# A change to a kernel

A Trainium2 kernel in raw Bass. Each change is traced through the code before it is run; then its result is given, and at the end why.

## The inputs

From the reference program:

~~~python
kernel_name = 'mk_gnn_preln_d4_gnn_r16_e0aee0'
~~~

The reference program's inputs, by name, type and shape:

~~~text
x: float32 [6250, 16]
src: int32 [206250]
dst: int32 [206250]
edge_attr_16: float32 [206250, 16]
edge_attr_6: float32 [206250, 6]
L0_gnn_W_gcn: float32 [16, 48]
L0_gnn_W1: float32 [48, 32]
L0_gnn_b1: float32 [32]
L0_gnn_W2: float32 [32, 16]
L0_gnn_b2: float32 [16]
L1_gnn_W1: float32 [6, 64]
L1_gnn_b1: float32 [64]
L1_gnn_W2: float32 [64, 256]
L1_gnn_b2: float32 [256]
L1_gnn_bias: float32 [16]
L1_gnn_gamma: float32 [16]
L1_gnn_beta: float32 [16]
L2_gnn_W1: float32 [64, 32]
L2_gnn_b1: float32 [64]
L2_gnn_W2: float32 [16, 64]
L2_gnn_b2: float32 [16]
L3_gnn_W_msg: float32 [16, 256]
L3_gnn_b_msg: float32 [256]
L3_gnn_W_attn: float32 [16, 256]
L3_gnn_b_attn: float32 [256]
~~~

## The kernel

This version passes the check below. Parts that the changes do not touch are left out, as marked.

~~~python
from contextlib import ExitStack
import concourse.bass as bass
from concourse import mybir
from concourse.alu_op_type import AluOpType as ALU
F32 = mybir.dt.float32
BF16 = mybir.dt.bfloat16
F16 = mybir.dt.float16
I32 = mybir.dt.int32
ACT = mybir.ActivationFunctionType
AX = mybir.AxisListType
P = 128
N = 6250
C = -(-N // P)
NP = C * P
E = 206250
L = -(-E // P)
D = 16
J = 26
NB = L // J
QB = 4
LQ = 440
# ... lines 22 to 24 left out
RW = 32
SKIP_QUAD = 1 << 18
NLO = P // D
NHI = NP // NLO
# ... lines 29 to 34 left out
NC = 7
NBLK = 8
GW = 4
NPIECE = 3
GP = 3
JP = J - GP * GW
# ... lines 41 to 45 left out
    def do(self, ins):
        ins.then_inc(self.sem, 1)
        self.n += 1
        return self.n
    def wait(self, n):
        self.eng.wait_ge(self.sem, self.base + n)
    def sync(self):
        self.eng.wait_ge(self.sem, self.base + self.n)
    def to(self, ins):
        self.do(ins)
        self.sync()
# ... lines 57 to 64 left out
def gnn_kernel(nc, a, out):
    ctx = ExitStack()
    def sb(name, shape, dt=F32, c=ctx):
        return c.enter_context(nc.sbuf_tensor(name, shape, dt))
# ... lines 69 to 85 left out
    with ctx:
# ... lines 87 to 95 left out
        same = sb("same", [P, L])
# ... lines 97 to 107 left out
        src_lo = sb("src_lo", [P, L])
        src_hi = sb("src_hi", [P, L])
# ... lines 110 to 119 left out
        through = sb("through", [P, P])
# ... lines 121 to 146 left out
        used, sems = [], ExitStack()
# ... lines 148 to 165 left out
        class At:
            def __init__(self, k, i=None):
                self.k, self.i, self.b = k, i, k % 2
            def of(self, per, more):
                return self.k * per + more if self.i is None else self.i * (2 * per) + (self.k * per + more)
            def half(self, per, more):
                return self.k // 2 * per + more if self.i is None else self.i * per + (self.k // 2 * per + more)
            def cols(self, size=J, more=0):
                return bass.ds(self.of(size, more), size)
            def plus(self, d):
                return At(self.k + d, self.i)
        def walk(e, n, step, ch=None, per=0, head=0, tail=2):
            for k in range(head):
                step(At(k))
            with e.Fori(0, (n - head - tail) // 2) as i:
                if ch:
                    ch.loop(i, 2 * per)
                step(At(head, i))
                step(At(head + 1, i))
            if ch:
                ch.end((n - head - tail) // 2)
            for k in range(n - tail, n):
                step(At(k))
# ... lines 189 to 191 left out
        c, sbl, psl, seml = stage("prep")
        with c:
# ... lines 194 to 208 left out
            JH = J // 2
# ... lines 210 to 544 left out
        c, sbl, psl, seml = stage("gcn")
        with c:
# ... lines 547 to 549 left out
            digits = [sbl(f"digits{b}", [P, J, P + C], BF16) for b in range(2)]
# ... lines 551 to 553 left out
            hot = [sbl(f"hot{q}", [P, NC, GW * P], BF16) for q in range(2)]
            held = [sbl(f"held{q}", [P, GW * P]) for q in range(2)]
            banks = ExitStack()
            pcnt = ps("gcn_cnt", [P, 512], banks)
            pacc = [ps(f"gcn_acc{q}", [P, 512], banks) for q in range(2)]
            psel = [ps(f"gcn_sel{q}", [P, 512], banks) for q in range(2)]
            s_v, s_clear, s_hi, s_lo, s_sq, s_mm, s_deg, s_sqrt, s_hot, s_acc, s_mask, s_sel, s_moved, s_idx = seml(
                "v", "clear", "hi", "lo", "sq", "mm", "deg", "sqrt", "hot", "acc", "mask", "sel", "moved", "idx")
            s_rows, s_got, s_run, s_st, s_kept = (
                seml(f"{n}0", f"{n}1") for n in ("rows", "got", "run", "st", "kept"))
            run_rows = runs[0].rearrange("(p l) f -> p l f", p=P)
            with nc.Block() as block:
                @block.sync
                def _(e):
                    def load_rows(at):
                        cols = bass.ds(at.of(J, JP), J - JP)
# ... lines 570 to 573 left out
                    def step(at):
# ... lines 575 to 597 left out
                def _(e):
# ... lines 599 to 620 left out
                    def ahead(at, g):
                        mask(at, g)
                        nxt, g = (at, g + 2) if g + 2 < GP else (at.plus(1), g + 2 - GP)
                        if nxt.k < NB:
                            chosen(nxt, g)
                    def step(at):
# ... lines 627 to 650 left out
                def _(e):
# ... lines 652 to 655 left out
                    def summed(at, g):
# ... lines 657 to 659 left out
                        for n in range(NC):
                            for part in range(NPIECE):
                                mm = e.matmul(pacc[q][:, :],
# ... lines 663 to 666 left out
                    def picked(at, g):
# ... lines 668 to 670 left out
                        for j in range(GW):
                            mm = e.matmul(psel[q][:, j * D:(j + 1) * D], held[q][:, j * P:(j + 1) * P], pick[:, :],
# ... lines 673 to 678 left out
                    def step(at):
                        nxt = at.plus(1)
# ... lines 681 to 696 left out
                def _(e):
# ... lines 698 to 705 left out
                    def low_digits(at, j0, j1):
                        for j in range(j0, j1):
                            if j == 0:
                                e.wait_ge(s_lo, at.of(1, 0))
                            e.activation(apart2[:, j, :], iota_f[:, :], ACT.Square, scale=-1.0,
                                         bias=src_lo[:, bass.ds(at.of(J, j), 1)]).then_inc(s_sq, 1)
                        if j1 == J:
                            e.wait_ge(s_sq, at.of(J, J))
                            e.wait_ge(s_mm, at.of(1, 1))
                            e.activation(digits[at.b][:, :, 0:P], apart2[:, :, :], ACT.Relu, scale=-1.0,
                                         bias=ones[:, 0:1]).then_inc(s_lo, 1)
                    def step(at):
# ... lines 718 to 729 left out
        c, sbl, psl, seml = stage("quads")
        with c:
# ... lines 732 to 748 left out
            edge_f, left = sbl("edge_f", [P, LQ]), sbl("left", [P, LQ])
# ... lines 750 to 753 left out
            s_v, s_zero, s_zd, s_pool, s_nq, s_cum, s_row, s_put, s_ld, s_thr, s_end, s_sh, s_back = seml(
                "v", "zero", "zd", "pool", "nq", "cum", "row", "put", "ld", "thr", "end", "sh", "back")
            c2, sbl, psl, seml = stage("gcn_nodes")
            with c2:
# ... lines 758 to 765 left out
                s_w, s_wt, s_w01, s_wc, s_a, s_t, s_at, s_u, s_ut, s_o, s_x = seml(
# ... lines 767 to 769 left out
                with nc.Block() as block:
# ... lines 771 to 796 left out
                    def _(e):
# ... lines 798 to 805 left out
                        for n in range(NGR + 2):
                            if n < NGR:
                                lo, hi = groups[n]
                                if n >= 2:
                                    e.wait_ge(s_at, n - 1)
                                for g in range(lo, hi):
                                    mm = e.transpose(pt[n % 2][0:D, (g - lo) * P:(g - lo + 1) * P], agg[:, g, :], ident[:, :])
                                mm.then_inc(s_t, 1)
                            if 1 <= n <= NGR:
                                lo, hi = groups[n - 1]
# ... lines 816 to 822 left out
                            if n >= 2:
                                lo, hi = groups[n - 2]
# ... lines 825 to 827 left out
                                for g in range(lo, hi):
                                    mm = e.matmul(po[n % 2][:, (g - lo) * D:(g - lo + 1) * D],
# ... lines 830 to 846 left out
                    def _(e):
# ... lines 848 to 891 left out
                        for n in range(NGR + 2):
                            if n < NGR:
                                lo, hi = groups[n]
# ... lines 895 to 898 left out
                            if n >= 2:
                                lo, hi = groups[n - 2]
# ... lines 901 to 967 left out
        c, sbl, psl, seml = stage("nnconv")
# ... lines 969 to 973 left out
        JN = J - GN * GW
        NG = -(-J // 4)
        with c:
# ... lines 977 to 982 left out
            msg = [sbl(f"msg{b}", [P, J, D]) for b in range(2)]
            run = [sbl(f"run{b}", [P, J, D]) for b in range(2)]
            key = [sbl(f"key{b}", [P, GN, GW * P], F16) for b in range(2)]
            blk = [sbl(f"blk{b}", [P, GN, GW * P], F16) for b in range(2)]
            hot = [sbl(f"hot{q}", [P, NC, GW * P], BF16) for q in range(2)]
            held = [sbl(f"held{q}", [P, GW * P]) for q in range(2)]
            pick2 = sbl("pick2", [P, 2 * D])
            banks = ExitStack()
            pt = [ps(f"nnconv_t{q}", [P, 512], banks) for q in range(2)]
            pacc = ps("nnconv_acc", [P, 512], banks)
            psel = ps("nnconv_sel", [P, 512], banks)
            pw = [ps(f"nnconv_w{q}", [P, 1024], banks) for q in range(2)]
            s_v, s_w, s_one, s_relu, s_msg, s_hot, s_acc, s_mask, s_sel, s_moved, s_idx = seml(
                "v", "w", "one", "relu", "msg", "hot", "acc", "mask", "sel", "moved", "idx")
            s_t, s_edge = (seml(f"{n}_even", f"{n}_odd") for n in ("t", "edge"))
            s_ef, s_rows, s_got, s_run, s_st, s_kept = (
# ... lines 999 to 1001 left out
            with nc.Block() as block:
                @block.sync
                def _(e):
# ... lines 1005 to 1013 left out
                    def load_ef(at):
                        cols = a["ef6"][:, at.cols(), :].rearrange("k (j t) p -> k t j p", t=2)
                        for t in range(2):
                            e.dma_start(ef[at.b][lane[t], :, :], cols[:, t, :, :]).then_inc(s_ef[at.b], 16)
                    def load_rows(at):
                        cols = bass.ds(at.of(J, JN), J - JN)
# ... lines 1020 to 1023 left out
                    def step(at):
# ... lines 1025 to 1054 left out
                def _(e):
# ... lines 1056 to 1066 left out
                    def matrices(at, g):
# ... lines 1068 to 1071 left out
                        for j in range(2 * g, min(2 * g + 2, JJ)):
                            mm = [e.matmul(to[:, t * 512 + (j - 2 * g) * 256:t * 512 + (j - 2 * g + 1) * 256],
# ... lines 1074 to 1077 left out
                    def summed(at, g):
# ... lines 1079 to 1081 left out
                        for n in range(NC):
                            for part in range(NPIECE):
                                mm = e.matmul(pacc[:, :],
# ... lines 1085 to 1088 left out
                    def picked(at, g):
# ... lines 1090 to 1092 left out
                        for j in range(GW):
                            at_col = q * GW * 2 * D + j * 2 * D
                            mm = e.matmul(psel[:, at_col:at_col + 2 * D], held[q][:, j * P:(j + 1) * P], pick2[:, :],
                                          start=True, stop=True)
                        mm.then_inc(s_sel, 1)
                    def step(at):
                        nxt = at.plus(1)
# ... lines 1100 to 1120 left out
                def _(e):
# ... lines 1122 to 1136 left out
                    def step(at):
# ... lines 1138 to 1152 left out
                def _(e):
# ... lines 1154 to 1171 left out
                    def mask(at, g):
                        q = (at.b * GN + g) % 2
                        e.wait_ge(s_acc, at.of(GN, g + 3))
                        e.wait_ge(s_sel, at.of(GN, g + 1))
                        e.scalar_tensor_tensor(out=held[q][:, :], in0=blk[at.b][:, g, :], scalar=blk_of[:, 0:1],
                                               in1=pacc[:, :], op0=ALU.is_equal, op1=ALU.mult).then_inc(s_mask, 1)
# ... lines 1178 to 1181 left out
                    def times(at, g):
# ... lines 1183 to 1191 left out
                        e.tensor_tensor(prod[g % 3][:, 0:n, :, :].rearrange("p (c t) o i -> p c t o i", t=2), w,
                                        hs[:, :, :, None, :].to_broadcast([P, n // 2, 2, D, D]),
                                        ALU.mult).then_inc(s_msg, 1)
                    def total(at, g):
                        n = min(4 * g + 4, J) - 4 * g
                        e.wait_ge(s_msg, at.of(NG, g + 3))
                        return ch.do(e.tensor_reduce(msg[at.b][:, 4 * g:4 * g + n, :], prod[g % 3][:, 0:n, :, :], AX.X, ALU.add))
                    def step(at):
# ... lines 1200 to 1222 left out
        c, sbl, psl, seml = stage("bn")
        with c:
            bias, gamma, beta = (sbl(n, [P, D]) for n in ("bias", "gamma", "beta"))
            part, mean, std = (sbl(n, [P, D]) for n in ("part", "mean", "std"))
            pm, pv = psl("m"), psl("v")
            s_w, s_v, s_p, s_m, s_std = seml("w", "v", "p", "m", "std")
            def bc_n(t):
                return t[:, None, :].to_broadcast([P, C, D])
            with nc.Block() as block:
                @block.sync
                def _(e):
                    for t, n in ((bias, "bias"), (gamma, "gamma"), (beta, "beta")):
                        e.dma_start(t[:, :], a[f"L1_gnn_{n}"].to_broadcast([P, D])).then_inc(s_w, 16)
                @block.tensor
                def _(e):
                    for k, t in enumerate((pm, pv)):
                        e.wait_ge(s_p, k + 1)
                        e.matmul(t[:, 0:D], ones[:, :], part[:, :], start=True, stop=True).then_inc(s_m, 1)
# ... lines 1241 to 1245 left out
                def _(e):
                    ch = Chain(e, s_v)
# ... lines 1248 to 1250 left out
                    e.wait_ge(s_w, 48)
# ... lines 1252 to 1254 left out
                    ch.do(e.tensor_reduce(part[:, :], tmp[:, :, :].rearrange("p c f -> p f c"), AX.X, ALU.add))
# ... lines 1256 to 1258 left out
                    ch.to(e.tensor_tensor(agg[:, :, :], agg[:, :, :], bc_n(mean), ALU.subtract))
                    ch.to(e.tensor_tensor(tmp[:, :, :], agg[:, :, :], bc_f(real), ALU.mult))
                    ch.to(e.tensor_tensor(tmp[:, :, :], tmp[:, :, :], tmp[:, :, :], ALU.mult))
                    ch.do(e.tensor_reduce(part[:, :], tmp[:, :, :].rearrange("p c f -> p f c"), AX.X, ALU.add))
# ... lines 1263 to 1267 left out
                    ch.to(e.tensor_tensor(agg[:, :, :], agg[:, :, :], bc_n(beta), ALU.add))
                    ch.to(e.tensor_tensor(x[:, :, :], x[:, :, :], agg[:, :, :], ALU.add))
        renew_semaphores()
        norm_and_table(2)
# ... lines 1272 to 1278 stand in the diff
        W = 2 * D + 2
        with c:
            line_at = [sbl(f"line_at{b}", [P, 2, NP2], I32) for b in range(2)]
            line = [sbl(f"line{b}", [P, 2, NP2, 4, RW]) for b in range(2)]
            Wz, W2, b1 = sbl("Wz", [P, 2 * H2]), sbl("W2", [2 * H2, 2 * D]), sbl("b1", [2 * H2, 1])
# ... lines 1284 to 1290 stand in the diff
            heldT = [sbl(f"heldT{b}", [P, T2, J + 1]) for b in range(2)]
            same_h = sbl("same_h", [P, T2, J + 1])
            same_r = sbl("same_r", [P, D, J + 1])
            got = [sbl(f"got{b}", [P, J, W + 2]) for b in range(2)]
            gT = [sbl(f"gT{q}", [P, JH, 2 * D]) for q in range(2)]
# ... lines 1296 to 1298 left out
            dots = sbl("dots", [P, JH, 7])
            cc = sbl("cc", [P, JH, 2])
            first = sbl("first", [P, JH, 2])
            second = sbl("second", [P, JH, 2])
# ... lines 1303 to 1325 stand in the diff
            line_rows = quad_lines.rearrange("(p l) f -> p l f", p=P)
            s_begun, s_got_l, s_got_r, s_st, s_kept = (seml(f"{n}0", f"{n}1") for n in ("begun", "got_l", "got_r", "st", "kept"))
            s_got = (s_got_l, s_got_r)
            start_rows = starts.rearrange("(p l) f -> p l f", p=P)
            run_rows = runs[2].rearrange("(p l) f -> p l f", p=P)
            def pairs(t, at):
                v = t[:, at.cols(2 * QB)]
                return v.rearrange("p (m q) -> p m q", q=QB)[:, :, 0:NP2] if len(v.shape) == 2 else v.rearrange(
                    "p (m q) f -> p m q f", q=QB)[:, :, 0:NP2, :]
            with nc.Block() as block:
                @block.sync
                def _(e):
                    e.wait_ge(s_one, 1)
                    w1, w2 = a["L2_W1T"], a["L2_W2T"]
                    for r0 in range(0, P, 2 * D):
                        d, s = slice(r0, r0 + D), slice(r0 + D, r0 + 2 * D)
                        for t, n in ((Wz[s, 0:H2], w1[0:D, :]), (Wz[d, 0:H2], w1[D:2 * D, :]),
                                     (Wz[d, H2:], w1[0:D, :]), (Wz[s, H2:], w1[D:2 * D, :])):
                            e.dma_start(t, n).then_inc(s_w, 16)
                    for r0 in (0, H2):
                        e.dma_start(b1[r0:r0 + H2, :], a["L2_gnn_b1"].rearrange("k f -> f k")).then_inc(s_w, 16)
                    e.dma_start(W2[0:H2, 0:D], w2).then_inc(s_w, 16)
                    e.dma_start(W2[H2:, D:], w2).then_inc(s_w, 16)
                    e.dma_start(b2.rearrange("k (n f) -> k n f", f=D),
                                a["L2_gnn_b2"][:, None, :].to_broadcast([1, 2 * JH, D])).then_inc(s_w, 16)
                    def load_begun(at):
                        e.dma_start(begun[at.b][:, :, :], start_rows[:, at.cols(), :]).then_inc(s_begun[at.b], 16)
# ... lines 1353 to 1357 left out
                    def step(at):
                        if at.k < NBL:
                            put_lines(at)
                        e.wait_ge(s_out, at.of(1, 1))
                        e.dma_start(run_rows[:, at.cols(), :], run[at.b][:, :, :]).then_inc(s_st[at.b], 16)
                        if at.k < NB - 5:
                            turn_wait(e, s_begT, at.of(1, 4))
# ... lines 1365 to 1370 left out
                    e.wait_ge(s_parts, 1)
                    for part in range(NPIECE):
                        e.dma_start(b2_rows[part:part + 1, :], b2_parts[:, part, :]).then_inc(s_w, 16)
                    for b in range(3):
                        e.wait_ge(s_begT, b + 1)
# ... lines 1376 to 1379 left out
                    e.wait_ge(s_w, 16 * (21 + NPIECE))
                @block.gpsimd
                def _(e):
                    e.iota(number_i[:, :], pattern=[[1, NHI]], base=0, channel_multiplier=0).then_inc(s_pool, 1)
                    e.wait_ge(s_one, 1)
                    def sources(at):
                        if at.k >= 2:
                            turn_wait(e, s_msg, at.of(1, -1))
# ... lines 1388 to 1399 left out
                    def ids_of(at):
                        turn_wait(e, s_ln[at.b], at.half(32 * NP2, 32 * NP2))
                        for m in range(2):
                            ids = line[at.b].bitcast(I32)[:, m, :, :, D + 2]
                            e.tensor_tensor(ids, ids, void_src[:, bass.ds(at.of(2 * QB, m * QB), NP2), :],
                                            ALU.add).then_inc(s_ids_part if m == 0 else s_ids, 1)
                    def step(at):
# ... lines 1407 to 1411 left out
                    walk(e, NB, step, head=2, tail=8)
                @block.tensor
                def _(e):
                    e.wait_ge(s_w, 16 * (21 + NPIECE))
                    e.sem_inc(s_acc, NR)
                    def hidden(at, half):
                        turn_wait(e, s_gT, at.of(2, half + 1))
                        turn_wait(e, s_zc, at.of(4, 2 * half + 4))
                        for t in range(4):
                            rows = slice(t * 2 * D, (t + 1) * 2 * D)
                            e.matmul(pz[:, t * 512:t * 512 + JH * 2 * D], Wz[rows, :],
                                     gT[half].rearrange("p j f -> p (j f)")[rows, :], start=True, stop=True).then_inc(s_z[t], 1)
                    def vectors(at, half, col):
                        if col == 0:
                            turn_wait(e, s_zc, at.of(4, 2 * half + 6))
                            turn_wait(e, s_vc, at.of(2, half + 1))
                            e.matmul(pv[half][:, 0:JH * 2 * D], ones_b[:, :], b2_rows[:, :], start=True, stop=False,
                                     skip_group_check=True)
                        mm = e.matmul(pv[half][:, col * 2 * D:(col + 1) * 2 * D], zT[:, col, :, :].rearrange("p t f -> p (t f)"), W2[:, :],
                                      start=False, stop=False, skip_group_check=True)
                        if col == JH - 1:
                            mm.then_inc(s_used, 1)
                    def phase(at, half, sums=()):
                        sums = list(sums)
                        for q in sums[:4]:
                            add(*q)
                        hidden(at, half)
                        for q in sums[4:8]:
                            add(*q)
                        rest = sums[8:]
                        for col in range(JH):
                            vectors(at, half, col)
                            if col % 2 and rest:
                                add(*rest.pop(0))
                        for q in rest:
                            add(*q)
                    def add(at, j):
                        half, col = divmod(j, JH)
# ... lines 1450 to 1460 stand in the diff
                        if at.k < NB - 1:
                            phase(at.plus(1), 1, first)
                        else:
                            second = first + second
                        if at.k < NB - 2:
                            phase(at.plus(2), 0, second)
# ... lines 1467 to 1469 left out
                    phase(At(0), 0)
                    phase(At(0), 1)
                    phase(At(1), 0)
                    walk(e, NB, step, head=2)
                @block.scalar
                def _(e):
# ... lines 1476 to 1491 stand in the diff
                            if pair == 0 and (at.k > 0 or part > 0):
                                e.wait_ge(s_used, at.of(2, part))
                            e.activation(zT.rearrange("p j t f -> p t j f")[:, 2 * pair:2 * pair + 2, :, :],
# ... lines 1495 to 1502 stand in the diff
                        if at.k > 0:
                            e.wait_ge(s_scan, at.of(1, 0))
                            e.copy(begunT[at.b][:, :, 0], heldT[1 - at.b][:, :, J]).then_inc(s_begT_part, 1)
                        e.copy(same_h[:, :, 1:], same[:, None, at.cols()].to_broadcast([P, T2, J])).then_inc(s_begT_part, 1)
                        e.copy(begunT[at.b][:, :, 1:], begun[at.b].rearrange("p j f -> p f j")).then_inc(s_begT, 1)
                    def held(at):
                        e.wait_ge(s_scan, at.of(1, 1))
                        from_dst = heldT[at.b].rearrange("p f j -> p j f")[:, 1:, :]
                        e.copy(got[at.b][:, :, 0:D], from_dst[:, :, 0:D]).then_inc(s_held, 1)
                        e.copy(got[at.b][:, :, W:W + 1], from_dst[:, :, D:D + 1]).then_inc(s_held_dis, 1)
                    def runs_of(at):
                        if at.k > 0:
                            e.wait_ge(s_run, at.of(1, 0))
                        e.copy(same_r[:, :, 1:], same[:, None, at.cols()].to_broadcast([P, D, J])).then_inc(s_same, 1)
                    def put_out(at):
                        e.wait_ge(s_run, at.of(1, 1))
                        e.wait_ge(s_kept[at.b], at.half(1, 1))
                        e.copy(run[at.b][:, :, :], runT[at.b][:, :, 1:].rearrange("p f j -> p j f")).then_inc(s_out, 1)
                    def step(at):
# ... lines 1522 to 1532 stand in the diff
                    for k in range(2):
                        begins(At(k))
# ... lines 1535 to 1543 stand in the diff
                    ch = Chain(e, s_v)
                    for t in (Wz, W2, pacc[0], pacc[1]):
                        ch.do(e.memset(t[:, :], 0.0))
                    ch.do(e.memset(ones_b[:, :], 1.0))
                    for t in got + [same_h, same_r]:
                        ch.do(e.memset(t[:, :, :], 0.0))
                    ch.do(e.memset(runT[1][:, :, J], 0.0))
                    ch.do(e.memset(begunT[0][:, :, 0], 0.0))
                    e.wait_ge(s_pool, 1)
# ... lines 1553 to 1559 stand in the diff
                        ch.to(e.tensor_scalar(digit, srci[:, cols], NLO - 1, None, ALU.bitwise_and))
                        ch.to(e.tensor_copy(src_lo[:, cols], digit))
                        ch.to(e.tensor_scalar(digit, srci[:, cols], NLO.bit_length() - 1, None, ALU.arith_shift_right))
                        ch.to(e.tensor_copy(src_hi[:, cols], digit))
# ... lines 1564 to 1567 left out
                    e.sem_inc(s_one, 1)
                    e.sem_inc(s_vfree, 2)
                    def fixed(at):
                        e.wait_ge(s_ln[at.b], at.half(32 * NP2, 32 * NP2))
                        for m in range(2):
                            e.tensor_copy(line[at.b][:, m, :, :, D + 1],
                                          void[:, bass.ds(at.of(2 * QB, m * QB), NP2), :]).then_inc(s_mk, 1)
                        if at.k < NBL - 2:
                            e.tensor_copy(line_at[at.b][:, :, :], pairs(edges_of, at.plus(2))).then_inc(s_at, 1)
                    e.wait_ge(s_w, 16 * 21)
                    for part in range(NPIECE):
                        ch.to(e.tensor_copy(b2_parts[:, part, :], b2[:, :]))
                        if part < NPIECE - 1:
                            ch.to(e.tensor_tensor(b2[:, :], b2[:, :], b2_parts[:, part, :], ALU.subtract))
                    e.sem_inc(s_parts, 1)
# ... lines 1583 to 1585 left out
                    def hold(at):
                        e.wait_ge(s_begT, at.of(1, 1))
                        e.wait_ge(s_begT_part, at.of(2, 1))
                        if at.k >= 2:
                            e.wait_ge(s_held, at.of(1, -1))
                            e.wait_ge(s_held_dis, at.of(1, -1))
                        ch.do(e.tensor_tensor_scan(rows(heldT[at.b]), rows(same_h), rows(begunT[at.b]), 0.0, ALU.mult, ALU.add))
                        ch.tell(s_scan)
                    def sums(at):
                        e.wait_ge(s_same, at.of(1, 1))
                        if at.k >= 2:
                            e.wait_ge(s_out, at.of(1, -1))
                        ch.to(e.tensor_copy(msgT[at.b][:, :, 0], runT[1 - at.b][:, :, J]))
                        ch.do(e.tensor_tensor_scan(rows(runT[at.b]), rows(same_r), rows(msgT[at.b]), 0.0, ALU.mult, ALU.add))
                        ch.tell(s_run)
                    def choose(at, j):
                        e.wait_ge(s_acc, at.of(J, j + 1))
                        e.tensor_scalar(hot_hi[(at.b * J + j) % NR][:, :], number[:, :], src_hi[:, bass.ds(at.of(J, j), 1)], None,
                                        ALU.is_equal).then_inc(s_hot, 1)
                    def turned(at, half):
                        if half == 0:
                            e.wait_ge(s_held, at.of(1, 1))
                            e.wait_ge(s_held_dis, at.of(1, 1))
                        e.wait_ge(s_got[half][at.b], at.half(16 * JH, 16 * JH))
                        if at.k > 0:
                            e.wait_ge(s_zc, at.of(4, 2 * half + 2))
                        e.transpose(gT[half][:, :, :], got[at.b][:, half * JH:(half + 1) * JH, 0:2 * D]).then_inc(s_gT, 1)
                    def messages(at, half):
# ... lines 1614 to 1618 left out
                        def both(t):
                            return t[:, :, None, :].to_broadcast(two)
                        def tt(out, in0, in1, op=ALU.mult):
                            return lambda: e.tensor_tensor(out, in0, in1, op)
                        def by_lane(t):
                            at_col = (2 * D, W)[t]
                            return gj[:, :, at_col:at_col + 1].to_broadcast([P, JH, D])
                        uw = dots[:, :, 6]
                        return [
# ... lines 1628 to 1635 left out
                            [tt(second[:, :, :], first[:, :, :], uw[:, :, None].to_broadcast([P, JH, 2]))],
                            [tt(second[:, :, :], dots[:, :, 3:5], second[:, :, :], ALU.subtract)],
                            [tt(second[:, :, 0], second[:, :, 0], cc[:, :, 1]), tt(second[:, :, 1], second[:, :, 1], cc[:, :, 0]),
                             tt(term[:, :, :, :], first[:, :, :, None].to_broadcast(two), V[:, :, :, :])],
                            [tt(mid[:, :, 0, :], xs, term[:, :, 0, :], ALU.subtract),
                             tt(mid[:, :, 1, :], xd, term[:, :, 1, :], ALU.subtract)],
                            [tt(term[:, :, 0, :], second[:, :, 0][:, :, None].to_broadcast([P, JH, D]), w),
                             tt(term[:, :, 1, :], second[:, :, 1][:, :, None].to_broadcast([P, JH, D]), u)],
                            [tt(m, m, term[:, :, :, :], ALU.subtract)],
                            [tt(sent[:, :, :], mid[:, :, 1, :], by_lane(1)),
# ... lines 1646 to 1667 stand in the diff
                        if at.k < NB - 1:
                            if cols:
                                choose(at, cols.pop(0))
                            e.wait_ge(s_vc, nxt.of(2, half + 3))
                            then = nxt.plus(half)
                            levels = messages(nxt, half)
# ... lines 1674 to 1682 stand in the diff
                                    turned(then, 1 - half)
# ... lines 1684 to 1695 stand in the diff
                    def step(at):
                        if at.k < NBL:
                            fixed(at)
                        half_step(at, 0)
# ... lines 1700 to 1702 left out
                            hold(at.plus(3))
                    for b in range(2):
                        hold(At(b))
                    turned(At(0), 0)
# ... lines 1707 to 1713 stand in the diff
            n7 = NHI // 7
            turn = prod.rearrange("p j t f -> p (j t f)")[:, 0:NHI]
            back = zT.rearrange("p j t f -> p (j t f)")[0:n7, 0:7 * P].rearrange("p (t n) -> p t n", t=7)
            with nc.Block() as block:
                @block.vector
                def _(e):
                    ch = Chain(e, s_u)
                    for k in range(2):
                        ch.do(e.tensor_copy(turn[:, k * HH:(k + 1) * HH], pacc[k][:, 0:HH]))
# ... lines 1723 to 1728 left out
                def _(e):
                    e.wait_ge(s_u, 2)
                    for t in range(7):
                        mm = e.transpose(pz[0:n7, t * P:(t + 1) * P], turn[:, t * n7:(t + 1) * n7], ident[:, :])
                    mm.then_inc(s_t, 1)
# ... lines 1734 to 1740 left out
            banks.close()
            node_sums(2, run[1][:, J - 1, :])
# ... lines 1743 to 1754 left out
        c, sbl, psl, seml = stage("attn")
        CH = D * D
        E4 = 4 * QB
        with c:
            banks = ExitStack()
# ... lines 1760 to 1767 left out
            X = sb("attn_X", [P, QB, 4, 2 * CH], c=banks)
# ... lines 1769 to 1772 left out
            s_w, s_v, s_one, s_turn, s_ef, s_t, s_prod, s_quad, s_taken, s_sub, s_e, s_x, s_state = seml(
# ... lines 1774 to 1780 left out
            with nc.Block() as block:
                @block.sync
                def _(e):
                    e.wait_ge(s_one, 1)
                    for r0 in range(0, P, RW):
                        for t, n in ((Wc[r0:r0 + D, 0:CH], a["L3_gnn_W_attn"]), (Wc[r0:r0 + D, CH:], a["L3_gnn_W_msg"]),
# ... lines 1787 to 1789 left out
                            e.dma_start(t, n).then_inc(s_w, 16)
                    def load(at):
                        e.dma_start(line[at.b][:, 0:NP2, :, :].rearrange("p q n f -> p q (n f)"),
                                    line_rows[:, bass.ds(at.of(QB, 0), NP2), :]).then_inc(s_line[at.b], 16)
# ... lines 1794 to 1801 left out
                    def keep_tops(at):
                        turn_wait(e, s_sub, at.of(2, 1))
                        e.dma_start(state_rows[:, at.cols(QB), 0:CH], S[at.b][:, :, 0:CH]).then_inc(s_tops[at.b], 16)
                    def keep(at):
# ... lines 1806 to 1810 left out
                        e.dma_start(state_rows[:, at.cols(QB), CH:], S[at.b][:, :, CH:]).then_inc(s_sc[at.b], 16)
# ... lines 1812 to 1817 left out
                def _(e):
# ... lines 1819 to 1842 left out
                    def step(at):
# ... lines 1844 to 1851 left out
                def _(e):
                    e.wait_ge(s_w, 16 * 5 * (P // RW))
                    def turned(at):
# ... lines 1855 to 1858 left out
                        for q in range(QB):
                            mm = e.transpose(pturn[:, q * P:(q + 1) * P], line[at.b][:, q, :, :].rearrange("p n f -> p (n f)"),
# ... lines 1861 to 1870 left out
                    def quad_sum(at, q):
                        turn_wait(e, s_prod, at.of(2, q // 2 + 1))
                        turn_wait(e, s_taken, at.of(QB, q + 1))
                        for n in range(4):
                            mm = e.matmul(pq[q % 2][:, :], ident[:, :], X[:, q, n, :], start=n == 0, stop=n == 3)
# ... lines 1876 to 1884 left out
                    def step(at):
# ... lines 1886 to 1901 left out
                def _(e):
# ... lines 1903 to 1914 left out
                    def step(at):
# ... lines 1916 to 1937 left out
                def _(e):
# ... lines 1939 to 1970 left out
                    def a_block(at):
                        Sb, Tb, So = S[at.b], T[at.b], S[1 - at.b]
                        prev, nxt = at.plus(-1), at.plus(1)
# ... lines 1974 to 2175 left out
        c, sbl, psl, seml = stage("store")
        s_out, = seml("out")
# ... lines 2178 to 2186 left out
def kernel(**inputs):
# ... lines 2188 to 2195 left out
    def lines(v):
        one = np.zeros((P * L + 4, RW), np.float32)
# ... lines 2198 to 2224 left out
~~~

## The check

Each version is built for the chip and then run in the instruction-level simulator with its race detector on. The run must end, and the outputs must be finite and agree with the reference within bounds. A version can fail by a data race, a semaphore race, a deadlock, NaN or inf, wrong values, a read of memory that it has not written, or a refusal by the build. The simulator fills memory that was never written with NaN and refuses most reads of bytes that still belong to an earlier tile.

## Change 1, to the kernel above

~~~diff
--- before.py
+++ after.py
@@ -1272,7 +1272,7 @@
         c, sbl, psl, seml = stage("sheaf")
         H2 = 64
         JH = J // 2
-        NR = 4
+        NR = 8
         HH = NHI // 2
         NP2 = QB // 2
         NBL = NBQ // NP2
@@ -1284,7 +1284,7 @@
             b2, b2_parts = sbl("b2", [1, JH * 2 * D]), sbl("b2_parts", [1, NPIECE, JH * 2 * D], BF16)
             b2_rows, ones_b = sbl("b2_rows", [NPIECE, JH * 2 * D], BF16), sbl("ones_b", [NPIECE, P], BF16)
             number_i = sbl("number_i", [P, NHI], I32)
-            number, low = sbl("number", [P, NHI], F16), sbl("low", [P, P], BF16)
+            number, low = sbl("number", [P, NHI], F16), sbl("low", [P, NLO, D])
             idx = [sbl(f"idx{b}", [P, J], I32) for b in range(2)]
             begun = [sbl(f"begun{b}", [P, J, T2]) for b in range(2)]
             begunT = [sbl(f"begunT{b}", [P, T2, J + 1]) for b in range(2)]
@@ -1303,23 +1303,20 @@
             term = sbl("term", [P, JH, 2, D])
             mid = sbl("mid", [P, JH, 2, D])
             sent = sbl("sent", [P, JH, D])
-            bits = sbl("bits", [P, NPIECE, JH, D], BF16)
             msgT = [sbl(f"msgT{b}", [P, D, J + 1]) for b in range(2)]
             runT = [sbl(f"runT{b}", [P, D, J + 1]) for b in range(2)]
             run = [sbl(f"run{b}", [P, J, D]) for b in range(2)]
             from_src = tmp
             banks = ExitStack()
-            lows = [sb(f"sheaf_lows{q}", [P, JH, P], BF16, banks) for q in range(2)]
-            hot_lo = sb("sheaf_hot_lo", [P, JH, P], BF16, banks)
-            wide = [[sb(f"sheaf_wide{b}{q}", [P, NPIECE, JH, P], BF16, banks) for q in range(2)] for b in range(2)]
-            hot_hi = [sb(f"sheaf_hot_hi{q}", [P, NHI], BF16, banks) for q in range(NR)]
+            wide = [[sb(f"sheaf_wide{b}{q}", [P, JH, NLO, D], c=banks) for q in range(2)] for b in range(2)]
+            hot_hi = [sb(f"sheaf_hot_hi{q}", [P, NHI], c=banks) for q in range(NR)]
             pv, pacc = ([ps(f"sheaf_{n}{q}", [P, 512], banks) for q in range(2)] for n in ("v", "acc"))
             pz = ps("sheaf_z", [P, 4 * 512], banks)
-            s_v, s_w, s_one, s_pool, s_parts, s_gT, s_zc, s_used, s_vc, s_vfree, s_hot, s_acc, s_wide, s_lows = seml(
-                "v", "w", "one", "pool", "parts", "gT", "zc", "used", "vc", "vfree", "hot", "acc", "wide", "lows")
+            s_v, s_w, s_one, s_pool, s_parts, s_gT, s_zc, s_used, s_vc, s_vfree, s_hot, s_acc, s_wide = seml(
+                "v", "w", "one", "pool", "parts", "gT", "zc", "used", "vc", "vfree", "hot", "acc", "wide")
             s_held_dis, = seml("held_dis")
-            s_lo, s_msg, s_held, s_scan, s_begT, s_begT_part, s_run, s_same, s_out = seml(
-                "lo", "msg", "held", "scan", "begT", "begT_part", "run", "same", "out")
+            s_msg, s_held, s_scan, s_begT, s_begT_part, s_run, s_same, s_out = seml(
+                "msg", "held", "scan", "begT", "begT_part", "run", "same", "out")
             s_z = seml(*(f"z{t}" for t in range(4)))
             s_at, s_mk, s_ids, s_ids_part = seml("line_at", "mk", "ids", "ids_part")
             s_ln, s_lst = (seml(f"{n}0", f"{n}1") for n in ("ln", "lst"))
@@ -1450,11 +1447,10 @@
                         if col == 0:
                             turn_wait(e, s_wide, at.of(2, half + 1))
                         turn_wait(e, s_hot, at.of(J, j + 1))
-                        for part in range(NPIECE):
-                            for k in range(2):
-                                mm = e.matmul(pacc[k][:, 0:HH], wide[at.b][half][:, part, col, :],
-                                              hot_hi[(at.b * J + j) % NR][:, k * HH:(k + 1) * HH],
-                                              start=False, stop=False, skip_group_check=True)
+                        for k in range(2):
+                            mm = e.matmul(pacc[k][:, 0:HH], wide[at.b][half][:, col, :, :].rearrange("p t f -> p (t f)"),
+                                          hot_hi[(at.b * J + j) % NR][:, k * HH:(k + 1) * HH],
+                                          start=False, stop=False, skip_group_check=True)
                         mm.then_inc(s_acc, 1)
                     def step(at):
                         first, second = ([(at, half * JH + j) for j in range(JH)] for half in range(2))
@@ -1476,16 +1472,11 @@
                     e.wait_ge(s_one, 1)
                     e.sem_inc(s_zc, 4)
                     e.sem_inc(s_vc, 2)
-                    def low_digits(at, half):
-                        if at.k > 0:
-                            e.wait_ge(s_lo, at.of(2, half - 1))
-                        e.copy(lows[half][:, :, :],
-                               src_lo[:, bass.ds(at.of(J, half * JH), JH)][:, :, None].to_broadcast([P, JH, P])).then_inc(s_lows, 1)
                     def copy_vectors(at, half):
                         e.wait_ge(s_used, at.of(2, half + 1))
                         e.wait_ge(s_vfree, at.of(2, half + 1))
                         e.copy(vec[half].rearrange("p j t f -> p (j t f)"), pv[half][:, 0:JH * 2 * D]).then_inc(s_vc, 1)
-                    def phase(at, part, digits=None):
+                    def phase(at, part):
                         for pair in range(2):
                             for t in (2 * pair, 2 * pair + 1):
                                 e.wait_ge(s_z[t], at.of(2, part + 1))
@@ -1495,8 +1486,6 @@
                                          pz.rearrange("p (t n) -> p t n", t=4)[:, 2 * pair:2 * pair + 2, 0:JH * 2 * D]
                                          .rearrange("p t (j f) -> p t j f", f=2 * D),
                                          ACT.Relu, bias=b1[:, 0:1]).then_inc(s_zc, 1)
-                        if digits:
-                            low_digits(*digits)
                         copy_vectors(at, part)
                     def begins(at):
                         e.wait_ge(s_begun[at.b], at.half(16, 16))
@@ -1522,11 +1511,11 @@
                         if at.k < NB - 2:
                             held(at.plus(2))
                         if at.k < NB - 1:
-                            phase(at.plus(1), 1, (at.plus(1), 1))
+                            phase(at.plus(1), 1)
                         if at.k < NB - 3:
                             begins(at.plus(3))
                         if at.k < NB - 2:
-                            phase(at.plus(2), 0, (at.plus(2), 0))
+                            phase(at.plus(2), 0)
                         put_out(at)
                         if at.k < NB - 1:
                             runs_of(at.plus(1))
@@ -1535,9 +1524,9 @@
                         held(At(k))
                     begins(At(2))
                     runs_of(At(0))
-                    phase(At(0), 0, (At(0), 0))
-                    phase(At(0), 1, (At(0), 1))
-                    phase(At(1), 0, (At(1), 0))
+                    phase(At(0), 0)
+                    phase(At(0), 1)
+                    phase(At(1), 0)
                     walk(e, NB, step, head=2, tail=4)
                 @block.vector
                 def _(e):
@@ -1553,7 +1542,7 @@
                     ch.do(e.tensor_copy(number[:, :], number_i[:, :]))
                     ch.sync()
                     ch.to(e.tensor_scalar(number_i[:, 0:P], number_i[:, 0:P], D.bit_length() - 1, None, ALU.arith_shift_right))
-                    ch.to(e.tensor_copy(low[:, :], number_i[:, 0:P]))
+                    ch.to(e.tensor_copy(low.rearrange("p t f -> p (t f)"), number_i[:, 0:P]))
                     for c0 in range(0, L, NHI):
                         cols = slice(c0, min(c0 + NHI, L))
                         digit = number_i[:, 0:cols.stop - c0]
@@ -1646,22 +1635,11 @@
                              tt(msgT[at.b][:, :, 1 + half * JH:1 + (half + 1) * JH].rearrange("p f j -> p j f"),
                                 mid[:, :, 0, :], by_lane(0))],
                         ]
-                    def widened(at, half):
-                        def hot():
-                            e.wait_ge(s_lows, at.of(2, half + 1))
-                            return e.tensor_tensor(hot_lo[:, :, :], lows[half][:, :, :],
-                                                   low[:, None, :].to_broadcast([P, JH, P]), ALU.is_equal)
-                        def copied(part):
-                            return lambda: e.tensor_copy(bits[:, part, :, :], sent[:, :, :])
-                        def left(part):
-                            out = bits[:, part + 1, :, :] if part == NPIECE - 2 else sent[:, :, :]
-                            return lambda: e.tensor_tensor(out, sent[:, :, :], bits[:, part, :, :], ALU.subtract)
-                        def spread(part):
-                            return lambda: e.tensor_tensor(
-                                wide[at.b][half][:, part, :, :].rearrange("p j (t f) -> p j t f", t=NLO),
-                                bits[:, part, :, None, :].to_broadcast([P, JH, NLO, D]),
-                                hot_lo.rearrange("p j (t f) -> p j t f", t=NLO), ALU.mult)
-                        return [[copied(0), hot], [left(0)], [copied(1)], [left(1)], [spread(0), spread(1), spread(2)]]
+                    def widen(at, half, col):
+                        return ch.do(e.scalar_tensor_tensor(
+                            out=wide[at.b][half][:, col, :, :], in0=low[:, :, :],
+                            scalar=src_lo[:, bass.ds(at.of(J, half * JH + col), 1)],
+                            in1=sent[:, col, None, :].to_broadcast([P, NLO, D]), op0=ALU.is_equal, op1=ALU.mult))
                     def half_step(at, half, chosen=True):
                         nxt = at.plus(1)
                         cols = list(range(half * JH, (half + 1) * JH)) if chosen else []
@@ -1674,9 +1652,7 @@
                             n_msg = len(levels)
                             if half == 1 and nxt.k < NB - 2:
                                 levels[0].append(lambda: e.tensor_copy(idx[nxt.b][:, :], srci[:, nxt.plus(2).cols()]))
-                            for k, level in enumerate(levels + widened(nxt, half)):
-                                if k == n_msg + 4 and nxt.k >= 2:
-                                    e.wait_ge(s_acc, at.of(J, (half + 1) * JH - J + NR))
+                            for k, level in enumerate(levels):
                                 for make in level:
                                     n = ch.do(make())
                                 if k == 4 and then.k < NB:
@@ -1684,12 +1660,16 @@
                                 if cols and k % 4 != 3:
                                     choose(at, cols.pop(0))
                                 ch.wait(n)
-                                if k == n_msg - 1:
-                                    e.sem_inc(s_vfree, 1)
-                                    if half == 1:
-                                        e.sem_inc(s_msg, 1)
-                                if k == n_msg:
-                                    e.sem_inc(s_lo, 1)
+                            e.sem_inc(s_vfree, 1)
+                            if half == 1:
+                                e.sem_inc(s_msg, 1)
+                            if nxt.k >= 2:
+                                e.wait_ge(s_acc, at.of(J, (half + 1) * JH - J + NR))
+                            for col in range(JH):
+                                widen(nxt, half, col)
+                                if cols and col % 3 == 2:
+                                    choose(at, cols.pop(0))
+                            ch.sync()
                             e.sem_inc(s_wide, 1)
                         for j in cols:
                             choose(at, j)
@@ -1707,7 +1687,7 @@
                     for half in range(2):
                         half_step(At(-1), half, chosen=False)
                     hold(At(2))
-                    walk(e, NB, step, ch, 2 * 29 + 4, head=2, tail=10)
+                    walk(e, NB, step, ch, 2 * (21 + JH) + 4, head=2, tail=10)
                     e.wait_ge(s_acc, NB * J + NR)
                     e.wait_ge(s_out, NB)
             s_u, s_t, s_sent, s_from = seml("u", "t", "sent", "from")
~~~

### Trace

**Step 1. Hunks in order.**
- `NR = 4` becomes 8. It sizes the `hot_hi` ring and sets its modulus, the seed `e.sem_inc(s_acc, NR)` and one `s_acc` wait.
- `low` becomes fp32 [P, NLO, D].
- `bits`, `lows` and `hot_lo` go. `wide` becomes four fp32 [P, JH, NLO, D] buffers, and `hot_hi` becomes eight fp32 [P, NHI] buffers.
- Semaphores `lows` and `lo` go.
- `add` issues two fp32 matmuls per column in place of six bf16 ones.
- Scalar: `low_digits` and the `digits` argument go.
- Vector: `low` is filled through a rearrange. `widened` is replaced by `widen`, with one `scalar_tensor_tensor` per column.
- `half_step`: `s_vfree` and `s_msg` are raised after the level loop, then come the `s_acc` wait, 13 widens with chooses between them, `ch.sync()` and `s_wide`.
- The chain count goes from `2 * 29 + 4` to `2 * (21 + JH) + 4`.

**Step 2. Sizes.** NP = 6272, NLO = 128/16 = 8, NHI = 784, JH = 13, HH = 392. `wide` was 4 x 9984 = 39936 bytes and is now 4 x 6656 = 26624. `lows` plus `hot_lo` gave up 9984, and `bits` 1248. `hot_hi` was 4 x 1568 = 6272 and is now 8 x 3136 = 25088. `low` grows by 256. The net is a reduction, so space is no problem.

**Step 3. Operand legality and values of `widen`.** `in0` is `low` [P,8,16] fp32, the scalar is an fp32 [P,1] of `src_lo`, `in1` is `sent[:, col, None, :]` broadcast to [P,8,16], and the output is SBUF fp32. `low` holds index >> 4, which is t. `src_lo` holds `srci & 7`, written by `ch.to(e.tensor_copy(src_lo[:, cols], digit))` on the same engine with a wait. The result is (t == src_lo) * sent, which is the intended one-hot spread. The matmul has both operands fp32, K = 128, 128 stationary columns and 392 output columns (1568 bytes, inside a 2 KiB bank). The accumulator starts from a memset of 0.0 with `start=False`, the zero-seed form that the Trainium skill's PSUM page calls safe. Legal.

**Step 4. Chain count.** The old half had 21 message instructions plus copied(0), hot, left(0), copied(1), left(1) and three spreads: 21 + 8 = 29. The new half has 21 + 13 = 34. The other 4 stay (hold 1, sums 2, idx copy 1). The total of 72 per step matches the new argument, given that the 21 unchanged ones are as before.

**Step 5. Removed waits.** `s_lows` ordered `lows` before `hot`, and `s_lo` ordered `lows` reuse. Both buffers are gone, along with every printed use. `sent` is read by the widens, and `ch.sync()` completes them before the next half rewrites it. `s_vfree` rises after `ch.wait(n)` on the last message level, as before. Nothing is left dangling in the printed lines.

**Step 6. Reuse of `wide`.** `wide[nxt.b][half]` was last read by adds of chunk k-1, where at.k = k. The wait is `at.of(J, (half + 1) * JH - J + NR)`. With seed 8 and k = 2, half 0, this is 52 + 13 - 26 + 8 = 47, so 39 adds: all of chunk 0 and j = 0..12 of chunk 1. These are exactly the readers of `wide[1][0]`. The NR terms cancel and the wait is exact.

**Step 7. Does the `hot_hi` ring still rotate?** `choose` writes `hot_hi[(at.b * J + j) % NR]` after `e.wait_ge(s_acc, at.of(J, j + 1))`. The seed is NR, so adds done >= k*26 + j + 1 - NR. That protects a slot only if its previous user is at least NR columns back. The index runs 0..51 and then restarts. With NR = 4, 52 % 4 = 0 and rotation is continuous. With NR = 8, 52 % 8 = 4.
- Chunk 0 to chunk 1: j = 25 has index 25, slot 1; the next has index 26, slot 2. Continuous.
- Chunk 1 to chunk 2: j = 22, 23, 24, 25 have indices 48..51, slots 0, 1, 2, 3. Chunk 2, j = 0..3 has slots 0, 1, 2, 3 again.

So `choose(At(2), 0)` overwrites slot 0, whose reader is add(1, 22), global number 48. Its wait is s_acc >= 53, so 45 adds, global numbers 0..44, up to j = 18 of chunk 1. Add 48 is not covered.

**Step 8. Does another wait cover it?** Tensor step at k = 1 ends with `phase(at.plus(2), 0, second)`, that is phase(3, 0). `second` is j = 13..25 of chunk 1. Adds 13..16 come first, then `hidden`, then 17..20. The last five go one at a time after odd columns: j = 21 after col 1, 22 after col 3, up to 25 after col 9. `s_used` rises at col 12, after all of them. Scalar then runs `copy_vectors` and raises `s_vc`, and vector waits `s_vc >= nxt.of(2, half + 3)` = 9 with nxt = 3. Minus the seed of 2, that is seven copies, the seventh being phase(3, 0). Since matmuls complete in program order on the Trainium skill's TensorE page, every choose after this wait is ordered behind add 48 and its followers. Slots 1, 2 and 3 are covered that way.

The first choose is not: the code is `if cols: choose(at, cols.pop(0))` and only then `e.wait_ge(s_vc, nxt.of(2, half + 3))`. `choose(At(2), 0)` is issued before the wait.

**Step 9. Earlier waits on the vector queue.** In half_step(1, 1), `s_vc >= 8` covers six copies, through phase(2, 1), which precedes phase(3, 0). Its `s_acc` wait for `wide` needs 26 adds. `choose(1, 25)` needs 52 - 8 = 44 adds. turned(3, 0) needs `s_zc` only from earlier phases, and it feeds phase(3, 0) rather than following it. hold(4) waits on begins(4), which scalar runs between phase(2, 1) and phase(3, 0), and on held(3), which is earlier still. sums waits on `s_same` and `s_out` of earlier work. `fixed(At(2))` waits on `s_ln`, the line gathers; nothing printed ties those to add 48. Lines 1700 to 1702 are left out, but any chunk-1 wait in the printed functions stays behind phase(3, 0).

The vector write of slot 0 can therefore run while the PE has still to read it for j = 22. The PE meanwhile needs `s_zc` from scalar between adds 45 and 48, so the gap is wide. The same happens at each even chunk 2, 4, ..., 60. If the overwrite wins, the message of column 22 also lands on a wrong node.

**Step 10. Deadlock?** The larger seed only relaxes `choose`. turned(nxt, 1) is still issued at level 4, after chooses needing no blocked add. The adds before `hidden` need `s_wide` of the previous step and the first four chooses. No cycle appears.

**Step 11. Weighing.** Space, operands, the chain count and reuse of `wide` hold. The ring fails: modulus 8 does not divide 52, and the first column of each even chunk overwrites a slot four columns old under a wait that assumes eight. The forecast is an unordered vector write against a tensor read of `hot_hi[0]`, with wrong values as the possible consequence.

Verdict before the run: it fails with a data race (chance of passing: 5 in 100).

### Result

The version failed with a data race.

~~~text
RaceCondition: Single-core race (core 0)
WRITE(sheaf_hot_hi0) without proper synchronization with prior op READ(sheaf_hot_hi0) which is PE instruction #13437, but this WRITE is only synchronized with PE instructions through #13425.
Prior Instruction I-7629 :  PE Matmult out=[dt.float32@sheaf_acc0_set:[[512, 128], [1, 392]]] in=[dt.float32@sheaf_hot_hi0_set:[[784, 128], [1, 392]], dt.float32@sheaf_wide11_set+1152:[[1664, 128], [1, 128]]] start_tensor_calc=False stop_tensor_calc=False tile_size=(128, 128) tile_position=(0, 0) 
Current Instruction I-9278 : DVE TensorScalarPtr out=[dt.float32@sheaf_hot_hi0_set:[[784, 128], [1, 784]]] in=[dt.float16@sheaf_number_set:[[784, 128], [1, 784]], dt.float32@src_hi_set:R[DVE_tmp_9283][[1612, 128], [1, 1]]] op0=AluOpType.is_equal reverse0=False op1=AluOpType.bypass reverse1=False apply_transpose=False is_tensor_scalar_addr=False is_scalar_tensor_tensor=False is_tensor_tensor_scan=False negate_second_output=False  update:S[sheaf_hot]++1
~~~

## Trying a fix

Steps 7 and 8 found this fault. `sheaf_hot_hi0` is slot 0; the DVE `TensorScalarPtr` is the first choose of an even chunk, and PE #13437, reading `sheaf_wide11`, is the uncovered add of column 22. `NR` must divide the 52 indices of two chunks, and `NR = 8` does not.

~~~diff
--- before.py
+++ after.py
@@ -1273,5 +1273,5 @@
         H2 = 64
         JH = J // 2
-        NR = 8
+        NR = 4
         HH = NHI // 2
         NP2 = QB // 2
~~~

Since 52 % 4 = 0, every slot's previous user is exactly four columns back, which the seeded wait covers. Wait and seed follow NR, and `hot_hi` shrinks by 12544 bytes per partition. The fp32 operands and per-column widens stay. Less slack risks a deadlock, but four chooses still precede `turned`, matching the four adds before `hidden`. A fault hidden behind the race, such as in the chain count, is the remaining risk. Chance of passing: 88 in 100.

The patched version passed the check.

The run confirms that a ring of four clears the race and that no second fault lay behind it in the simulator; it was not run on a chip. The patch cures the fault, because the seeded wait now reaches every slot's previous user. It gives up the deeper ring, a part of the change. Another place to mend is `choose(at, cols.pop(0))`, which could move below the `s_vc` wait; no run tested that.

## Why change 1 failed

The rule comes from the code: a wait on `s_acc` seeded with `NR` protects a slot only if its last user is at least `NR` columns back. For that wait alone to protect every slot, `NR` must divide 2 * J; the "must divide" of the try holds only in that sense, since step 8 shows the `s_vc` wait covering slots 1 to 3. Before the change, `NR = 4` divided 52 and kept that distance at the wrap. A chip can be harmed too: the Trainium skill's overview calls unsynchronised access by two engines a real hazard, and the PE may still wait on `s_zc` before j = 22.

The trace in hindsight. The forecast was right. Step 7 decided it with 52 % 8 = 4, and step 8 with the place of the first choose. Two details are false, and neither bears on the verdict. Step 1 gives NR one `s_acc` wait, but besides the one in `choose`, which does not name NR, the printed code has two that do: the one for `wide` and the final `e.wait_ge(s_acc, NB * J + NR)`. Step 9 says that `hold(4)` waits on `held(3)`, but `e.wait_ge(s_held, at.of(1, -1))` asks for 3, which `held(2)` supplies; that is earlier still. Recounted: the 47 and 39 of step 6, the nine and seven of step 8, the 34 and 44 behind step 9, and the last even chunk 60. Step 4 took the 21 message instructions partly from lines left out; the patched version passed with the new chain count. Step 9 left lines 1700 to 1702 and the source of `s_ln` open, and the message settles that no unseen wait covered this read. Wrong values on a chip: not run.

To carry over. When the depth of a ring indexed by `(at.b * J + j) % NR` changes, check that NR divides the period 2 * J; if it does not, slot 0 is rewritten at the wrap when its previous user is fewer than NR columns back, and a wait seeded with NR does not cover it. Then look for another wait that orders the rewrite after that read.
